# A change to a kernel

A Trainium2 kernel in raw Bass. Each change is traced through the code before it is run; then its result is given, and at the end why.

## The inputs

From the reference program:

~~~python
kernel_name = 'mk_sandwich_d1_jaxref_r8_e04fa8'
_drawn_inputs = setup_inputs
def setup_inputs(seed: int=0):
    np.random.seed(seed)
    _w = jnp.asarray
    def _L0_attn_setup():
        import jax, jax.numpy as jnp
        import numpy as np
        DIM = 256
        HIDDEN = 256
        HEADS = 4
        HD = HIDDEN // HEADS
        EPS = 1e-06
        BATCH = 4
        SEQ = 256
        key = jax.random.key(seed)
        k0, k1, k2, k3 = jax.random.split(key, 4)
        s = 0.02
        x = jax.random.normal(k0, (BATCH, SEQ, DIM), dtype=jnp.float32)
        W_in = jax.random.normal(k1, (HIDDEN, DIM), dtype=jnp.float32) * s
        W_gate = jax.random.normal(k2, (4 * HIDDEN, HIDDEN), dtype=jnp.float32) * s
        b_gate = jnp.zeros((4 * HIDDEN,), dtype=jnp.float32)
        rms_w = jnp.ones((HD,), dtype=jnp.float32)
        W_out = jax.random.normal(k3, (DIM, HIDDEN), dtype=jnp.float32) * s
        return {'x': x, 'W_in': W_in, 'W_gate': W_gate, 'b_gate': b_gate, 'rms_w': rms_w, 'W_out': W_out}
    _L0_attn_in = _L0_attn_setup()
    def _L0_ffn_setup():
        import jax, jax.numpy as jnp
        import numpy as np
        ALPHA = 1.702
        LIMIT = 7.0
        TOP_K = 4
        B, S, H = (1, 128, 256)
        E, D = (16, 256)
        key = jax.random.key(seed)
        ks = jax.random.split(key, 7)
        s = 0.02
        return {'hidden_states': jax.random.normal(ks[0], (B, S, H), dtype=jnp.float32), 'router_weight': jax.random.normal(ks[1], (E, H), dtype=jnp.float32) * s, 'router_bias': jax.random.normal(ks[2], (E,), dtype=jnp.float32) * s, 'gate_up_proj': jax.random.normal(ks[3], (E, H, 2 * D), dtype=jnp.float32) * s, 'gate_up_proj_bias': jax.random.normal(ks[4], (E, 2 * D), dtype=jnp.float32) * s, 'down_proj': jax.random.normal(ks[5], (E, D, H), dtype=jnp.float32) * s, 'down_proj_bias': jax.random.normal(ks[6], (E, H), dtype=jnp.float32) * s}
    _L0_ffn_in = _L0_ffn_setup()
    _d = {'L0_attn_x': _L0_attn_in['x'], 'L0_attn_W_in': _L0_attn_in['W_in'], 'L0_attn_W_gate': _L0_attn_in['W_gate'], 'L0_attn_b_gate': _L0_attn_in['b_gate'], 'L0_attn_rms_w': _L0_attn_in['rms_w'], 'L0_attn_W_out': _L0_attn_in['W_out'], 'L0_ffn_router_weight': _L0_ffn_in['router_weight'], 'L0_ffn_router_bias': _L0_ffn_in['router_bias'], 'L0_ffn_gate_up_proj': _L0_ffn_in['gate_up_proj'], 'L0_ffn_gate_up_proj_bias': _L0_ffn_in['gate_up_proj_bias'], 'L0_ffn_down_proj': _L0_ffn_in['down_proj'], 'L0_ffn_down_proj_bias': _L0_ffn_in['down_proj_bias']}
    _x0 = _d['L0_attn_x']
    _d['L0_attn_x'] = jax.random.normal(jax.random.fold_in(jax.random.key(seed), 1), (16, 256, 256), dtype=_x0.dtype)
    del _x0
    return _d
def setup_inputs(seed=0):
    import zlib
    import numpy as np
    out = dict(_drawn_inputs(seed))
    spreads = {'L0_attn_b_gate': (0.0, 0.1), 'L0_attn_rms_w': (1.0, 0.2)}
    factors = {}
    for name, (base, spread) in spreads.items():
        noise = np.random.default_rng([zlib.crc32(name.encode()), seed]).standard_normal(out[name].shape)
        drawn = base * np.exp(spread * noise) if base else spread * noise
        out[name] = jnp.asarray(drawn.astype(out[name].dtype))
    for name, factor in factors.items():
        out[name] = (out[name] * factor).astype(out[name].dtype)
    return out
~~~

## The kernel

This version passes the check below. Parts that the changes do not touch are left out, as marked.

~~~python
import concourse.bass as bass
from concourse import mybir
from contextlib import ExitStack
import math
import numpy as np
P = 128
BATCH, SEQ, DIM = 16, 256, 256
TOKENS = BATCH * SEQ
HEADS, HD = 4, 64
PAIRS = 2
KT = DIM // P
BLK = 512
BT = BLK // P
NBLK = TOKENS // BLK
# ... lines 15 to 17 left out
E, TOPK, FF = 16, 4, 256
# ... lines 19 to 21 left out
ZROWS = TOKENS * TOPK
TILES = (ZROWS + E * (P - 1)) // P
UN = 8
YU = 12
ARENA = 15136
MU = 16
NB = 3
NX = 3
A_LAG, D_LAG = 3, 4
HELD = 12
EARLY = 48
PADS_AT = 24
EARLY_AT = 4
# ... lines 35 to 41 stand in the diff
LN_EPS, RMS_EPS = 1e-5, 1e-6
MAGIC = float(0x5F1FFFF9)
ROOT_A, ROOT_B = 0.375 * 0.703952253, 0.375 * 0.703952253 * 2.38924456
SUMS = 2
PART = 1024
PARTS_GU, PARTS_DN = E * KT * 2 * FF // PART, E * KT * DIM // PART
PARTS = PARTS_GU + PARTS_DN
GU0 = PARTS_DN + 1
SLOTS = PARTS + 2
# ... lines 51 to 57 stand in the diff
X_BITS, A_BITS = 11, 9
C_IDENT, C_HALF, C_IOTA, C_BASE, C_DEST, C_SEL = 0, 128, 130, 146, 162, 178
C_PAD = C_SEL + 8 * P
C_SPARE = C_PAD + 2 * E
C_LEN = C_SPARE + 2 * SPARE
DUMP0 = TOKENS
B_TRI, B_ONE = 0, 128
B_LEN = 256
def constants():
    c = np.zeros((P, C_LEN), np.float32)
    p = np.arange(P)
    c[:, C_IDENT:C_IDENT + P] = np.eye(P)
    c[:, C_HALF:C_HALF + 2] = (p[:, None] // HD) == np.arange(2)
# ... lines 71 to 99 left out
def build(nc, x, w_in, w_gate, b_gate, rms_w, w_out, w_router, b_router, w_gu, b_gu, w_dn, b_dn,
# ... lines 101 to 108 left out
    with ctx:
# ... lines 110 to 133 left out
        PS = ctx.enter_context(nc.psum_tensor("PS", [P, 8, 512], f32))
# ... lines 135 to 140 left out
        def cut(n, parts=P):
            lo = at[0]
            at[0] += n
            assert at[0] <= ARENA
# ... lines 145 to 156 left out
        x2T = yn_flat.rearrange("p (k t) -> p k t", k=KT)
        WoT = cut(PAIRS * DIM).rearrange("p (k g) -> p k g", k=PAIRS)
        WrT = cut(KT * E).rearrange("p (k g) -> p k g", k=KT)
# ... lines 160 to 180 left out
        sT = [W[0:E, (SUMS * NBLK * PART + g * BLK):(SUMS * NBLK * PART + (g + 1) * BLK)] for g in range(NBLK)]
        z, z2 = [[W[:, n * PART:(n + 1) * PART].rearrange("p (u d) -> p u d", u=BT) for n in range(a * NBLK, (a + 1) * NBLK)]
                 for a in range(SUMS)]
        sat = [0]
        def tiny(n, dt=f32, parts=P):
            lo = sat[0]
            sat[0] += n
            assert sat[0] <= 1024
            v = small[0:parts, lo:lo + n]
            return v if dt == f32 else v.bitcast(dt)
        bG = tiny(CHUNKS)
        rmsw = tiny(1)
        r_sub = tiny(E)
        mv1 = tiny(NTILE * 2).rearrange("p (j s) -> p j s", s=2)
        r1 = tiny(NTILE)
        nv, na, nb_, ny = tiny(NTILE), tiny(NTILE), tiny(NTILE), tiny(NTILE)
        st2 = tiny(BT * 6).rearrange("p (j s) -> p j s", s=6)
        mv2 = tiny(BT * 2).rearrange("p (j s) -> p j s", s=2)
        mv3 = tiny(BT * 2).rearrange("p (j s) -> p j s", s=2)
        mr1 = tiny(NTILE)
        rs = tiny(BT + BT * HEADS + BT)
        r2, mr2, mr3 = tiny(BT), tiny(BT), tiny(BT)
        rT = tiny(P, parts=BT * HEADS)
        top = tiny(BT * 8).rearrange("p (j s) -> p j s", s=8)
        topi = tiny(BT * 8, u32).rearrange("p (j s) -> p j s", s=8)
        logit = PS[:, 7, 0:BT * E].rearrange("p (j s) -> p j s", s=E)
        wexp = tiny(BT * E).rearrange("p (j s) -> p j s", s=E)
        wsum = tiny(BT)
        dest = K[:, C_DEST:C_DEST + BT]
        st4 = tiny(2 * BT * 6).rearrange("p (j s) -> p j s", s=6)
        mv4 = tiny(2 * BT * 2).rearrange("p (j s) -> p j s", s=2)
        r4, mr4 = [[tiny(2 * BT) for _ in range(2)] for _ in range(2)]
        slot = [tiny(BT * TOPK, i32) for _ in range(2)]
        cnt_i = tiny(E, i32)
        ends, rise = tiny(E), tiny(E)
        taken = tiny(E + 1)
        from_row, row_sum = tiny(1), tiny(1)
        cols = tiny(2)
        ssq = tiny(PARTS)
        peak, peak_all, expo = tiny(1), tiny(1), tiny(1, i32)
        w_scale = [tiny(1), tiny(1)]
        gu_one, gu_inv, act_scale, y_inv = tiny(1), tiny(1), tiny(1), tiny(1)
# ... lines 223 to 229 left out
        before = sb("before", [P, E], bf16)
# ... lines 231 to 238 left out
        blk_in = [sem(f"blk_in{b}") for b in range(NBLK)]
# ... lines 240 to 252 left out
        x2_ready, x2T_mm, x2T_ready = sem("x2_ready"), sem("x2T_mm"), sem("x2T_ready")
        log_mm, wdiff, wexp_ready = sem("log_mm"), sem("wdiff"), sem("wexp_ready")
        chosen_ready, rank_mm, before_ready = sem("chosen_ready"), sem("rank_mm"), sem("before_ready")
        slot_ready = sem("slot_ready")
        rows_sent = [sem(f"rows_sent{b}") for b in range(2)]
        v_link = sem("v_link")
# ... lines 259 to 268 left out
        z2_in = [sem(f"z2_in{n}") for n in range(NBLK)]
# ... lines 270 to 276 left out
        def steps(step):
            for s in range(NBLK + 2):
                step(s)
# ... lines 280 to 285 left out
        def held(table, top, eng, first, n):
            _, values = nc.values_load_multi_w_load_instructions(
                table[0:1, ds(first, n)], engines=[eng], min_val=0, max_val=top,
# ... lines 289 to 294 left out
        def tiles(step, eng=None, name=None):
            known = []
            for j in range(TILES + D_LAG):
# ... lines 298 to 302 left out
                if name:
                    step(j, known[j] if j < TILES else None, known[j - D_LAG] if j >= D_LAG else None)
                else:
                    step(j)
# ... lines 307 to 312 left out
        def on(s0, lag):
            return 0 <= s0 - lag < NBLK
        @block.sync
        def _(sp):
# ... lines 317 to 327 left out
            sp.dma_start(WrT[:, 0, :], w_router[:, 0, :]).then_inc(s_w, 16)
            sp.dma_start(WrT[0:P - 1, 1, :], w_router[0:P - 1, 1, :]).then_inc(s_w, 16)
            sp.dma_start(WrT[P - 1:P, 1, :], b_router[P - 1:P, :]).then_inc(s_w, 16)
# ... lines 331 to 334 left out
            sp.dma_start(r_sub, w_router[P - 1:P, KT - 1, :].to_broadcast([P, E])).then_inc(s_w, 16)
# ... lines 336 to 361 left out
            for b in range(XRING + 1, NBLK):
                ring_x(b)
            sp.wait_ge(zero_ready, 1)
            for a in range(SUMS):
                sp.dma_start(sums[a][0:TOKENS, :].rearrange("(n p) d -> p n d", p=P),
                             zero[:, :].unsqueeze(1).to_broadcast([P, NTILE, DIM])).then_inc(zero_sent, 16)
            spare = routed[PAD0:PAD0 + SPARE * P, :].rearrange("(k p) d -> p k d", p=P)
            sp.dma_start(spare[:, :, 0:ROW - 2], K[:, C_PAD - DIM:C_SPARE - 2].unsqueeze(1).to_broadcast([P, SPARE, ROW - 2])).then_inc(pad_sent, 16)
            sp.dma_start(spare[:, :, ROW - 2:ROW], K[:, C_SPARE:C_LEN].rearrange("p (k d) -> p k d", d=2)).then_inc(pad_sent, 16)
            for t in range(NBLK - XRING, NBLK):
# ... lines 372 to 377 left out
            sp.wait_ge(gate_mm, NBLK * CHUNKS)
            rows_at, pairs_at = [], []
            for j in range(TILES):
                h, at, left = part(j)
                if at == 0:
# ... lines 383 to 385 left out
                    for lane in range(2):
                        sp.wait_ge(rows_sent[lane], 16 * (BT * TOPK // 2) * (NBLK if h else EARLY_AT + 1))
                if len(rows_at) == j:
                    top = PAD0 + (SPARE - 1) * P
                    rows_at += held(tab_row[h], top, mybir.EngineType.SP, at, min(HELD, left))
                    pairs_at += held(tab_m[h], top * (ROW // 2) + DIM // 2 + E - 1, mybir.EngineType.SP, at, min(HELD, left))
# ... lines 392 to 402 left out
            for g in range(NBLK):
                sp.dma_start(z[g], sums[0][BLK * g:BLK * (g + 1), :].rearrange("(u p) d -> p u d", p=P)).then_inc(blk_in[g], 16)
                sp.dma_start(z2[g], sums[1][BLK * g:BLK * (g + 1), :].rearrange("(u p) d -> p u d", p=P)).then_inc(z2_in[g], 16)
            sp.wait_ge(out_sent, 16 * NBLK)
        @block.tensor
        def _(pe):
            mm = nc.tensor.matmul
            pe.wait_ge(s_gate, 16 * 2)
            for n in range(2):
                for m in range(KT):
                    for k in range(KT):
                        last = mm(PS[:, 2 * n + m, :], WiT[:, k, m * P:(m + 1) * P],
                                  WgT[:, k, n * 512:(n + 1) * 512], start=(k == 0), stop=(k == KT - 1))
                    last.then_inc(wc_mm, 1)
            def keep_busy(count, bank):
                for _ in range(count):
                    mm(PS[:, bank, 0:B_LEN], triB, KB[:, :], start=True, stop=True)
            def transposes_x(t):
                pe.wait_ge(xn_ready, t + 1)
                for k in range(KT):
                    for j in range(BT):
                        last = nc.tensor.transpose(PS[:, k, j * P:(j + 1) * P], xn[:, j, k * P:(k + 1) * P], ident)
                    last.then_inc(xT_mm, 1)
            def gates(t, c):
                if t or c >= 2:
                    pe.wait_ge(gate_act, 8 * t + (c - 1))
                for k in range(KT):
                    if c == 0:
                        pe.wait_ge(xT_ready, 2 * t + (k + 1))
                    last = mm(PS[:, 2 + c % 2, :], WcT[:, k, c * P:(c + 1) * P], xT[:, k, :],
# ... lines 433 to 440 stand in the diff
                        last = mm(PS[:, 6, HEADS * j + 2 * q:HEADS * j + 2 * q + 2], csq[:, q, j * P:(j + 1) * P],
                                  K[:, C_HALF:C_HALF + 2], start=True, stop=True)
                last.then_inc(ms_mm, 1)
            def rms_transpose(t):
                pe.wait_ge(rms_ready, t + 1)
                nc.tensor.transpose(PS[0:BT * HEADS, 6, P:2 * P], rs[:, BT:BT + BT * HEADS], ident).then_inc(rT_mm, 1)
# ... lines 447 to 454 stand in the diff
                        lo = C_SEL + (j * PAIRS + q) * P
                        last = mm(PS[:, 4 + q, j * P:(j + 1) * P], K[0:BT * HEADS, lo:lo + P], rT,
                                  start=True, stop=True)
                last.then_inc(rb_mm, 1)
            def out_product(t):
                pe.wait_ge(h_ready, t + 1)
                for j in range(BT):
                    for q in range(PAIRS):
                        last = mm(PS[:, 4 + j // 2, (j % 2) * DIM:(j % 2 + 1) * DIM], hT[:, q, j * P:(j + 1) * P],
                                  WoT[:, q, :], start=(q == 0), stop=(q == PAIRS - 1))
                last.then_inc(y_mm, 1)
            def transposes_x2(t):
                pe.wait_ge(x2_ready, t + 1)
                for k in range(KT):
                    for j in range(BT):
                        last = nc.tensor.transpose(PS[:, k, j * P:(j + 1) * P], x2[:, j, k * P:(k + 1) * P], ident)
# ... lines 471 to 477 stand in the diff
                pe.wait_ge(x2T_ready, 2 * t + 2)
                for j in range(BT):
                    for k in range(KT):
                        last = mm(PS[:, 7, E * j:E * (j + 1)], x2T[:, k, j * P:(j + 1) * P], WrT[:, k, :],
                                  start=(k == 0), stop=(k == KT - 1))
                last.then_inc(log_mm, 1)
            def ranks(t):
                pe.wait_ge(chosen_ready, t + 1)
                pe.wait_ge(before_ready, t + 1)
                R = PS[:, 7, 256:256 + BT * E].rearrange("p (j e) -> p j e", e=E)
                if t == EARLY_AT:
                    mm(PS[:, 7, 448:448 + E], oneB, before[:, :], start=True, stop=False)
                    mm(PS[:, 7, 448:448 + E], oneB, chosen[:, 0, :], start=False, stop=False)
                    for j in range(1, BT):
                        mm(PS[:, 7, 448:448 + E], oneB, chosen[:, j, :], start=False, stop=(j == BT - 1))
                mm(R, triB, chosen[:, :, :], start=True, stop=False)
                mm(R, oneB, before[:, :].unsqueeze(1).to_broadcast([P, BT, E]), start=False, stop=False)
                for j in range(BT - 1):
                    last = mm(R[:, j + 1:BT, :], oneB,
                              chosen[:, j:j + 1, :].to_broadcast([P, BT - 1 - j, E]),
                              start=False, stop=(j == BT - 2))
                last.then_inc(rank_mm, 1)
            def peaks(n):
                pe.wait_ge(peak_ready, n + 1)
                nc.tensor.transpose(PS[:, 7, 320:320 + P], spread, ident).then_inc(peak_mm, 1)
            def table_rows(h):
                pe.wait_ge(cols_ready, h + 1)
                n = LATE if h else EARLY
                for i in range(2):
                    last = mm(PS[0:1, 2, P + i * P:P + i * P + n], cols[:, i:i + 1], K[:, C_IDENT:C_IDENT + n],
                              start=True, stop=True)
                last.then_inc(tab_mm, 1)
            def step(s):
                new, mid, old = on(s, 0), on(s, 1), on(s, 2)
                for c in range(CHUNKS):
                    if (s, c) == (NBLK, 2):
# ... lines 514 to 539 stand in the diff
            transposes_x(0)
            pe.wait_ge(kb_ready, 1)
            steps(step)
            pe.wait_ge(low_done, PARTS)
            def row_transposes(j):
                pe.wait_ge(x_in[j % UN], 16 * (j // UN + 1))
                if j >= 1:
                    pe.wait_ge(xq_ready, j)
                for k in range(2 * KT):
                    last = nc.tensor.transpose(xT16[:, k * P:(k + 1) * P], xrow[j % UN][:, k * P:(k + 1) * P], ident16[:, :])
                last.then_inc(x_mm, 1)
            def gate_up(j, e):
                acc = PS[:, acc_bank(j), :]
# ... lines 553 to 556 left out
                for k in range(KT):
                    hi, lo = [w[:, h * PART + k * 2 * FF:h * PART + (k + 1) * 2 * FF] for h in range(2)]
                    mm(acc, xq[j % NX][:, k, :], hi, start=(k == 0), stop=False)
                    mm(acc, xq[j % NX][:, k, :], lo, start=False, stop=False)
                    last = mm(acc, xq[j % NX][:, KT + k, :], hi, start=False, stop=(k == KT - 1))
# ... lines 562 to 568 left out
            def down(j, e):
# ... lines 570 to 574 left out
                for k in range(KT):
                    hi, lo = [w[:, h * PART // 2 + k * DIM:h * PART // 2 + (k + 1) * DIM] for h in range(2)]
                    mm(acc, ah[j % 2][:, k, :], hi, start=(k == 0), stop=False)
                    mm(acc, ah[j % 2][:, k, :], lo, start=False, stop=False)
                    last = mm(acc, al[j % 2][:, k, :], hi, start=False, stop=(k == KT - 1))
                last.then_inc(y2_mm, 1)
            def tile_step(j, new, old):
# ... lines 582 to 585 left out
                if j >= D_LAG:
                    down(j - D_LAG, old)
                if j < TILES:
                    gate_up(j, new)
                if j == COUNT_AT:
                    pe.wait_ge(before_ready, NBLK + 1)
                    mm(PS[:, 2, 0:E], oneB, before[:, :], start=True, stop=True).then_inc(cnt_mm, 1)
# ... lines 593 to 603 left out
            def biases(g):
# ... lines 605 to 607 left out
                for u in range(BT):
                    last = mm(PS[:, 2 * (g % 3) + u // 2, (u % 2) * DIM:(u % 2 + 1) * DIM],
# ... lines 610 to 615 left out
            for g in range(NBLK):
                biases(g)
                if g + 2 < NBLK:
                    transpose_weights(g + 2)
        @block.scalar
        def _(act):
# ... lines 622 to 652 left out
            def norm_x1(t):
                act.wait_ge(r3_ready, t + 1)
                if t:
                    act.wait_ge(lo_ready, t)
                for j in range(BT):
                    last = nc.scalar.activation(x2[:, j, 0:DIM - 1], block_x(t)[:, j, 0:DIM - 1],
                                                ACT.Identity, bias=mr3[:, j:j + 1], scale=rs[:, j:j + 1])
                last.then_inc(x2_ready, 1)
            def row_high(t):
                if t < 2:
                    act.wait_ge((bias_out, nrow_out)[t], 16)
                act.wait_ge(x2_ready, t + 1)
                if t >= 2:
                    for lane in range(2):
                        act.wait_ge(rows_sent[lane], 16 * (BT * TOPK // 2) * (t - 1))
                copy(rows16[t % 2][:, :, 0:DIM], x2, scale=float(2 ** X_BITS)).then_inc(hi_ready, 1)
            def square(t):
                act.wait_ge(cell_ready, t + 1)
                if t:
                    act.wait_ge(y_mm, t)
                nc.scalar.activation(csq, cell, ACT.Square).then_inc(csq_ready, 1)
            def rms_row(t):
                act.wait_ge(rT_mm, t + 1)
                copy(rT, PS[0:BT * HEADS, 6, P:2 * P]).then_inc(rT_ready, 1)
            def tanh_c(t):
                act.wait_ge(cn_ready, t + 1)
                nc.scalar.activation(cn, cn, ACT.Tanh, scale=rmsw).then_inc(tanh_ready, 1)
            def norm_y(t):
                act.wait_ge(r2_ready, t + 1)
                if t:
                    act.wait_ge(log_mm, t)
                for j in range(BT):
                    last = nc.scalar.activation(yn[:, j, :], PS[:, 4 + j // 2, (j % 2) * DIM:(j % 2 + 1) * DIM],
                                                ACT.Identity, bias=mr2[:, j:j + 1], scale=r2[:, j:j + 1])
                last.then_inc(yn_ready, 1)
            def evac_x2(t):
                for k in range(KT):
                    act.wait_ge(x2T_mm, 2 * t + (k + 1))
                    copy(x2T[:, k, :], PS[:, k, :]).then_inc(x2T_ready, 1)
            def weights_exp(t):
                act.wait_ge(wdiff, t + 1)
                nc.scalar.activation(wexp, wexp, ACT.Exp).then_inc(wexp_ready, 1)
# ... lines 695 to 714 left out
            def weight_work(s, c):
                for n, at in enumerate(SQUARE_AT):
                    if at == (s, c):
                        squares(n)
                for n, at in enumerate(CONV_DN + CONV_GU):
                    if at == (s, c):
                        high(n)
            def step(s):
                new, mid, old = on(s, 0), on(s, 1), on(s, 2)
                for c in range(CHUNKS):
                    if c == 4 and old:
                        evac_x2(s - 2)
                    if c == 4 and mid:
                        tanh_c(s - 1)
                    if c == 0 and mid:
                        square(s - 1)
# ... lines 731 to 733 left out
                    if new:
                        gate_chunk(s, c)
                    if c == CHUNKS - 1 and mid:
                        norm_y(s - 1)
                    if c == CHUNKS - 1 and old:
                        row_high(s - 2)
                    if c == 1 and on(s, -1):
                        act.wait_ge(r1_ready, (1, 2, 3, 3, 3, 4, 5, 6)[s + 1])
                        norm_x(s + 1)
                    if c == 3 and mid:
                        rms_row(s - 1)
                    if c == 3 and old:
                        norm_x1(s - 2)
# ... lines 747 to 757 stand in the diff
                    act.wait_ge(gu_mm, j + 1 - NX)
                copy(xq[j % NX].rearrange("p k t -> p (k t)"), xT16).then_inc(xq_ready, 1)
            def tile_step(j):
                if j + 1 < TILES:
                    evac_row(j + 1)
                if 0 <= j - A_LAG < TILES:
                    t = j - A_LAG
                    act.wait_ge(aT_mm, t + 1)
                    copy(ah[t % 2], PS[:, 4 + t % 2, 0:FF].rearrange("p (k t) -> p k t", k=KT),
                         scale=act_scale).then_inc(ah_ready, 1)
                if j >= D_LAG:
                    t = j - D_LAG
                    u = t % YU
# ... lines 771 to 792 left out
            for g in range(NBLK):
                norm_z(g)
                if g + 4 < NBLK:
                    evac_weights(g + 4)
        @block.gpsimd
        def _(pool):
# ... lines 799 to 802 left out
            def scatter(t):
                b = t % 2
                per = BT * TOPK // 2
                pool.wait_ge(slot_ready, t + 1)
# ... lines 807 to 815 left out
            for e in range(E):
# ... lines 817 to 819 left out
                pool.dma_start(W[:, (GU0 + 1 + e) * PART:(GU0 + 2 + e) * PART].rearrange("p (k x) -> p k x", k=KT),
                               neg_mem[e:e + 1, :].unsqueeze(1).to_broadcast([P, KT, 2 * FF]),
                               accum_op=ALU.add).then_inc(minus_done, 16)
            for t in range(NBLK - 1):
                scatter(t)
            def last_row(jk):
                t = NBLK - 1
                if jk == 0:
                    pool.wait_ge(slot_ready, t + 1)
# ... lines 829 to 844 left out
            pool.wait_ge(x1_sent, 16 * NBLK)
            for g in range(NBLK):
# ... lines 847 to 849 left out
        def _(dve):
# ... lines 851 to 882 left out
            v.tensor_tensor(WrT[:, 0, :], WrT[:, 0, :], r_sub, ALU.subtract).then_inc(wr_ready, 1)
            v.tensor_tensor(WrT[0:P - 1, 1, :], WrT[0:P - 1, 1, :], r_sub[0:P - 1, :], ALU.subtract).then_inc(wr_ready, 1)
# ... lines 885 to 897 left out
            def scan(t):
                dve.wait_ge(gate_act, 8 * t + 4)
                L(v.tensor_tensor(g_i, g_i, g_c, ALU.mult))
                dve.sem_inc(u_ready, 1)
                dve.wait_ge(f_ready, t + 1)
                for q in range(PAIRS):
                    for b in range(BLK // SEQ):
                        w = slice(b * SEQ, (b + 1) * SEQ)
                        last = v.tensor_tensor_scan(cell[:, q, w], g_f[:, q, w], g_i[:, q, w], 0.0,
                                                    ALU.mult, ALU.add)
                last.then_inc(cell_ready, 1)
# ... lines 909 to 917 left out
            def residual(t):
                dve.wait_ge(yn_ready, t + 1)
                L(v.tensor_tensor(block_x(t), block_x(t), yn, ALU.add))
                stats(lambda j: block_x(t)[:, j, :], mv3, LN_EPS)
            def block_norms(t, mid, old, ahead):
                if not old:
                    L(v.memset(nv[:, 0:BT], 1.0))
                if ahead:
                    L(v.tensor_scalar(nv[:, BT + BT * HEADS:2 * BT + BT * HEADS], mv1[:, BT * ahead:BT * (ahead + 1), 1],
                                      LN_EPS, None, ALU.add))
                if mid:
                    dve.wait_ge(ms_mm, t + 1)
                    L(v.tensor_scalar(nv[:, BT:BT + BT * HEADS], PS[:, 6, 0:BT * HEADS], 1.0 / HD, RMS_EPS,
                                      ALU.mult, ALU.add))
                    def done(ins):
                        ins.then_inc(rms_ready, 1)
                        dve.wait_ge(rms_ready, t + 1)
                    w = BT + BT * HEADS + (BT if ahead else 0)
                    newton(w, rs[:, 0:w], done)
                else:
                    newton(BT, rs[:, 0:BT])
                if old:
                    v.scalar_tensor_tensor(mr3, mv3[:, :, 0], -1.0, rs[:, 0:BT], ALU.mult, ALU.mult).then_inc(r3_ready, 1)
                if ahead:
                    n = slice(BT * ahead, BT * (ahead + 1))
                    L(v.tensor_copy(r1[:, n], rs[:, BT + BT * HEADS:2 * BT + BT * HEADS]))
                    v.scalar_tensor_tensor(mr1[:, n], mv1[:, n, 0], -1.0, r1[:, n], ALU.mult, ALU.mult).then_inc(r1_ready, 1)
            def y_stats(t):
                dve.wait_ge(y_mm, t + 1)
                stats(lambda j: PS[:, 4 + j // 2, (j % 2) * DIM:(j % 2 + 1) * DIM], mv2, 4 * LN_EPS)
            def y_norm(done=r2_ready):
                a, b, y, x = na[:, 0:BT], nb_[:, 0:BT], ny[:, 0:BT], nv[:, 0:BT]
                L(v.tensor_scalar(y.bitcast(i32), x.bitcast(i32), -0.5, MAGIC, ALU.mult, ALU.add))
                L(v.tensor_tensor(a, y, y, ALU.mult))
                L(v.scalar_tensor_tensor(b, a, -ROOT_A, x, ALU.mult, ALU.mult))
                L(v.scalar_tensor_tensor(y, b, ROOT_B, y, ALU.add, ALU.mult))
                L(v.tensor_tensor(a, y, y, ALU.mult))
                L(v.scalar_tensor_tensor(b, a, 64.0 / 9, x, ALU.mult, ALU.mult))
                L(v.scalar_tensor_tensor(a, b, -10.0 / 3, b, ALU.add, ALU.mult))
                L(v.scalar_tensor_tensor(r2, a, 5.0, y, ALU.add, ALU.mult))
                v.scalar_tensor_tensor(mr2, mv2[:, :, 0], -1.0, r2, ALU.mult, ALU.mult).then_inc(done, 1)
            def scale_cell(t):
                dve.wait_ge(rb_mm, t + 1)
                v.tensor_tensor(cn, cell, PS[:, 4:6, :], ALU.mult).then_inc(cn_ready, 1)
            def hidden(t):
                dve.wait_ge(tanh_ready, t + 1)
                v.scalar_tensor_tensor(hT, g_o[t % 2], 1.0, cn, ALU.add, ALU.mult).then_inc(h_ready, 1)
            JK = [P, BT, TOPK, E]
            def choose(t):
                dve.wait_ge(log_mm, t + 1)
                for j in range(BT):
                    last = v.max(top[:, j, :], logit[:, j, :])
                L(last, True)
                for j in range(BT):
                    last = v.max_index(topi[:, j, :], top[:, j, :], logit[:, j, :])
                L(last)
                v.tensor_tensor(wexp, logit, top[:, :, 0:1].to_broadcast([P, BT, E]), ALU.subtract).then_inc(wdiff, 1)
                L(v.tensor_tensor(oh[:, :, :, :], K[:, C_IOTA:C_IOTA + E].unsqueeze(1).unsqueeze(1).to_broadcast(JK),
                                  topi[:, :, 0:TOPK].unsqueeze(3).to_broadcast(JK), ALU.is_equal))
                with nc.allow_low_precision("counts up to four are exact in bfloat16"):
                    v.tensor_reduce(chosen[:, :, :], oh[:, :, :, :].rearrange("p j k e -> p j e k"), AX,
                                    ALU.add).then_inc(chosen_ready, 1)
            def row_low(t):
                dve.wait_ge(hi_ready, t + 1)
                v.scalar_tensor_tensor(rows16[t % 2][:, :, DIM:2 * DIM], x2, float(2 ** X_BITS),
                                       rows16[t % 2][:, :, 0:DIM], ALU.mult, ALU.subtract).then_inc(lo_ready, 1)
            def row_tails(t):
                Wb = Wd[:, ds(BT * t, BT), :]
                tails = rows[t % 2][:, :, DIM:ROW].rearrange("p j (e two) -> p j e two", two=2)
                v.tensor_scalar(tails[:, :, :, 0].bitcast(i32), dest.unsqueeze(2).to_broadcast([P, BT, E]),
                                float(BLK * t), None, ALU.add)
                dve.wait_ge(wexp_ready, t + 1)
                dve.wait_ge(chosen_ready, t + 1)
                L(v.tensor_tensor(wexp, wexp, chosen[:, :, :], ALU.mult))
                L(v.tensor_reduce(wsum, wexp, AX, ALU.add))
                L(v.reciprocal(wsum, wsum))
                L(v.tensor_tensor(Wb, wexp, wsum.unsqueeze(2).to_broadcast([P, BT, E]), ALU.mult))
                L(v.tensor_scalar(tails[:, :, :, 1], Wb, 0.5, None, ALU.mult))
            def slots(t):
                dve.wait_ge(rank_mm, t + 1)
                L(v.tensor_tensor(slot_e[:, :, :], PS[:, 7, 256:256 + BT * E].rearrange("p (j e) -> p j e", e=E),
                                  K[:, C_BASE:C_BASE + E].unsqueeze(1).to_broadcast([P, BT, E]), ALU.add))
                if t == EARLY_AT:
                    L(v.tensor_copy(cnt_i, PS[:, 7, 448:448 + E]))
                L(v.tensor_tensor(prod[:, :, :, :], oh[:, :, :, :],
                                  slot_e[:, :, :].unsqueeze(2).to_broadcast(JK), ALU.mult))
                with nc.allow_low_precision("one term of a sum is not zero, and it is an integer"):
                    v.tensor_reduce(slot[t % 2].rearrange("p (j k) -> p j k", k=TOPK), prod[:, :, :, :], AX,
                                    ALU.add).then_inc(slot_ready, 1)
                L(v.tensor_reduce(mstep[:, :], chosen[:, :, :].rearrange("p j e -> p e j"), AX, ALU.add))
                v.tensor_tensor(before[:, :], before[:, :], mstep[:, :], ALU.add).then_inc(before_ready, 1)
            def peak_row(which):
                lo, hi = ((0, PARTS_GU), (PARTS_GU, PARTS))[which]
                dve.wait_ge(squared, 1 + (PARTS_DN if which else PARTS))
                L(v.tensor_reduce(peak, ssq[:, lo:hi], AX, ALU.max))
                v.tensor_copy(spread, peak.to_broadcast([P, P])).then_inc(peak_ready, 1)
# ... lines 1014 to 1037 left out
            lows = [0]
            def low():
                n = lows[0]
                lows[0] += 1
                dve.wait_ge(high_done, n + 1)
                hi, lo = halves(order(n))
                e = 2 if order(n) >= PARTS_GU else 1
                v.scalar_tensor_tensor(lo, source(order(n)).rearrange("p (e x) -> p e x", e=e), w_scale[e - 1],
                                       hi, ALU.mult, ALU.subtract).then_inc(low_done, 1)
            def table_cols(h):
# ... lines 1048 to 1050 left out
                if h:
                    L(v.tensor_tensor(full, full, taken[:, 0:E], ALU.subtract))
# ... lines 1053 to 1067 left out
            def left_over():
# ... lines 1069 to 1071 left out
                L(v.tensor_tensor(taken[:, 1:E], ends[:, 1:E], ends[:, 0:E - 1], ALU.subtract))
                L(v.tensor_tensor(rise, taken[:, 1:E + 1], taken[:, 0:E], ALU.subtract))
# ... lines 1074 to 1076 left out
            def table_ints(h):
                n = LATE if h else EARLY
                row_at, e_at = [PS[0:1, 2, P + i * P:P + i * P + n] for i in range(2)]
                dve.wait_ge(tab_mm, h + 1)
                v.tensor_copy(tab_e[h][:, :], e_at)
                L(v.tensor_scalar(e_base[:, 0:n], e_at, float(DIM // 2), None, ALU.add))
                v.tensor_copy(tab_row[h][:, :], row_at)
                v.scalar_tensor_tensor(tab_m[h][:, :], row_at, float(ROW // 2), e_base[:, 0:n], ALU.mult,
                                       ALU.add).then_inc(tab_ready, 1)
            def step(s):
                mid, old = on(s, 1), on(s, 2)
                if mid:
                    scan(s - 1)
                if s == 1:
                    peak_row(1)
                if s == 4:
                    scales(0)
                if old:
# ... lines 1095 to 1101 stand in the diff
                    dve.wait_ge(blk_in[ahead], 16)
                    stats_x(ahead)
                if mid or old:
                    block_norms(s - 1, mid, old, ahead)
                if s == 1:
# ... lines 1107 to 1147 stand in the diff
                                       act_scale, ah[j % 2], ALU.mult, ALU.subtract).then_inc(al_ready, 1)
            def tile_step(j):
                if 0 <= j - A_LAG < TILES:
                    a_low(j - A_LAG)
                if j < TILES:
                    b = j % NB
                    acc = PS[:, acc_bank(j), :]
                    dve.wait_ge(sg_ready, j + 1)
                    L.send(v.tensor_scalar(up[j % 2], acc[:, FF:2 * FF], gu_hi, gu_lo, ALU.min, ALU.max))
                    L(v.scalar_tensor_tensor(glu[j % 2], sg[b], 1.0, acc[:, 0:FF], ALU.add, ALU.mult))
                    v.scalar_tensor_tensor(act_[b], glu[j % 2], glu_hi, up[j % 2], ALU.min, ALU.mult).then_inc(act_ready, 1)
                if j == COUNT_AT:
                    dve.wait_ge(cnt_mm, 1)
# ... lines 1161 to 1163 left out
                if j == COUNT_AT + 3:
                    table_ints(1)
# ... lines 1166 to 1190 left out
            for p in range(NBLK // 2):
# ... lines 1192 to 1227 left out
~~~

## The check

Each version is built for the chip and then run in the instruction-level simulator with its race detector on. The run must end, and the outputs must be finite and agree with the reference within bounds. A version can fail by a data race, a semaphore race, a deadlock, NaN or inf, wrong values, a read of memory that it has not written, or a refusal by the build. The simulator fills memory that was never written with NaN and refuses most reads of bytes that still belong to an earlier tile.

## Change 1, to the kernel above

~~~diff
--- before.py
+++ after.py
@@ -35,7 +35,6 @@
 COUNT_AT = 8
 LATE = TILES - EARLY
 SPARE = TILES - ZROWS // P
-STEADY = 4
 LIMIT, ALPHA = 7.0, 1.702
 GLU_TOP = LIMIT * (1.0 + math.tanh(LIMIT * ALPHA / 2))
 EXP_LOW = 40
@@ -51,7 +50,7 @@
 XRING = 5
 CONV_DN = ((1, 4), (1, 6), (2, 2), (2, 4), (2, 6), (3, 2), (3, 4), (3, 6))
 CONV_GU = ((4, 4), (4, 6), (5, 2), (5, 4), (5, 6), (6, 2), (6, 4), (6, 6), (7, 2), (7, 4), (7, 6),
-           (8, 0), (8, 2), (8, 4), (8, 5), (8, 6))
+           (8, 0), (8, 1), (8, 2), (8, 3), (9, 0))
 SQUARE_AT = (((0, 4),) * 2 + ((0, 5),) * 2 + ((0, 6),) * 2 + ((0, 7),) * 2
              + ((1, 2), (1, 3), (1, 3), (1, 5), (1, 5), (1, 7), (1, 7))
              + ((2, 0),) + ((2, 4),) * 3 + ((2, 5),) + ((3, 0),) + ((3, 4),) * 3)
@@ -433,8 +432,7 @@
                               start=(k == 0), stop=(k == KT - 1))
                 last.then_inc(gate_mm, 1)
             def mean_square(t):
-                if not STEADY <= t + 1 < NBLK:
-                    keep_busy(8, 6)
+                keep_busy(8, 6)
                 pe.wait_ge(csq_ready, t + 1)
                 for j in range(BT):
                     for q in range(PAIRS):
@@ -447,8 +445,7 @@
             def rms_spread(t):
                 if t:
                     pe.wait_ge(yn_ready, t)
-                if not STEADY <= t + 1 < NBLK:
-                    keep_busy(6, 4)
+                keep_busy(6, 4)
                 pe.wait_ge(rT_ready, t + 1)
                 for q in range(PAIRS):
                     for j in range(BT):
@@ -471,7 +468,7 @@
                     last.then_inc(x2T_mm, 1)
             def logits(t):
                 if t:
-                    pe.wait_ge(slot_ready, t)
+                    pe.wait_ge(chosen_ready, t)
                 else:
                     pe.wait_ge(wr_ready, 2)
                     pe.wait_ge(scale_ready, 1)
@@ -514,26 +511,41 @@
                         table_rows(0)
                     if c == CHUNKS - 1 and on(s, -1):
                         transposes_x(s + 1)
-                    if 0 < s < STEADY and c == 0:
+                    if s and new and c == 0:
                         keep_busy(6, 6)
                     if new:
                         gates(s, c)
+                    if (s, c) == (NBLK, 1):
+                        keep_busy(24, 6)
                     if c == 1 and mid:
                         mean_square(s - 1)
                     if (s, c) in ((1, 2), (4, 0)):
                         peaks(s // 4)
+                    if (s, c) == (NBLK, 3):
+                        keep_busy(10, 3)
                     if c == 3 and mid:
                         rms_transpose(s - 1)
                     if c == 3 and mid:
                         rms_spread(s - 1)
                     if c == 3 and old:
                         transposes_x2(s - 2)
-                    if c == 4 and old:
-                        logits(s - 2)
-                    if c == 4 and mid:
-                        out_product(s - 1)
-                    if c == 6 and old:
-                        ranks(s - 2)
+                    if s < NBLK:
+                        if c == 4 and old:
+                            logits(s - 2)
+                        if c == 4 and mid:
+                            out_product(s - 1)
+                        if c == 6 and old:
+                            ranks(s - 2)
+                if s == NBLK:
+                    keep_busy(10, 3)
+                    out_product(NBLK - 1)
+                    logits(NBLK - 2)
+                    keep_busy(40, 3)
+                if s == NBLK + 1:
+                    ranks(NBLK - 2)
+                    keep_busy(6, 3)
+                    logits(NBLK - 1)
+                    ranks(NBLK - 1)
             pe.wait_ge(s_const, 32)
             pe.wait_ge(s_w, 16 * 8)
             pe.wait_ge(wc_copy, 4)
@@ -747,11 +759,34 @@
                     if c == 5 and old:
                         weights_exp(s - 2)
                     weight_work(s, c)
+            def next_to_last():
+                s = NBLK
+                square(s - 1)
+                rms_row(s - 1)
+                norm_x1(s - 2)
+                weight_work(s, 0)
+                tanh_c(s - 1)
+                evac_x2(s - 2)
+                for c in range(1, 4):
+                    weight_work(s, c)
+                row_high(s - 2)
+                norm_y(s - 1)
+            def last():
+                s = NBLK + 1
+                norm_x1(s - 2)
+                weights_exp(s - 3)
+                evac_x2(s - 2)
+                weight_work(s, 0)
+                weights_exp(s - 2)
+                row_high(s - 2)
             act.wait_ge(r1_ready, 1)
             norm_x(0)
             evac_x(0)
             act.wait_ge(half_b, 1)
-            steps(step)
+            for s in range(NBLK):
+                step(s)
+            next_to_last()
+            last()
             def evac_row(j):
                 act.wait_ge(x_mm, j + 1)
                 if j >= NX:
@@ -1095,7 +1130,7 @@
                     residual(s - 2)
                 if on(s, 3):
                     row_low(s - 3)
-                if s in (2, 3, 4, 5, 6, 7, 8):
+                if s in (2, 3, 4, 5, 6, 7):
                     low()
                 ahead = s + 2 if XRING <= s + 2 < NBLK else 0
                 if ahead:
@@ -1107,41 +1142,61 @@
                     scales(1)
                 if on(s, 3):
                     row_tails(s - 3)
-                if s in (2, 3, 5, 6, 7, 8):
+                if s in (2, 3, 5, 6, 7):
                     low()
-                if s == 8:
-                    low()
-                if s == NBLK + 1:
-                    slots(s - 3)
                 if mid:
                     scale_cell(s - 1)
                     if on(s, 3):
                         slots(s - 3)
                     hidden(s - 1)
-                if s == 8:
-                    low()
-                if s == NBLK:
-                    table_ints(0)
                 if old:
                     choose(s - 2)
-                if s in (1, 2, 3, 4, 5, 6, 7, 8):
+                if s >= 1:
                     low()
                 if mid:
                     y_stats(s - 1)
                     y_norm()
                 if s == 3:
                     peak_row(0)
-                if s == 8:
-                    low()
                 if s == EARLY_AT + 3:
                     table_cols(0)
                     left_over()
-                if s == NBLK + 1:
-                    row_low(s - 2)
-                    row_tails(s - 2)
-                    slots(s - 2)
-                    assert lows[0] == PARTS
-            steps(step)
+            def next_to_last():
+                s = NBLK
+                scan(s - 1)
+                residual(s - 2)
+                row_low(s - 3)
+                block_norms(s - 1, True, True, 0)
+                row_tails(s - 3)
+                low()
+                slots(s - 3)
+                scale_cell(s - 1)
+                low()
+                hidden(s - 1)
+                table_ints(0)
+                low()
+                low()
+                y_stats(s - 1)
+                y_norm()
+                row_low(s - 2)
+            def last():
+                s = NBLK + 1
+                residual(s - 2)
+                block_norms(s - 1, False, True, 0)
+                choose(s - 3)
+                low()
+                row_tails(s - 3)
+                slots(s - 3)
+                low()
+                choose(s - 2)
+                row_low(s - 2)
+                row_tails(s - 2)
+                slots(s - 2)
+                assert lows[0] == PARTS
+            for s in range(NBLK):
+                step(s)
+            next_to_last()
+            last()
             def a_low(j):
                 dve.wait_ge(ah_ready, j + 1)
                 v.scalar_tensor_tensor(al[j % 2], PS[:, 4 + j % 2, 0:FF].rearrange("p (k t) -> p k t", k=KT),
~~~

### Trace

1. The hunks, in order.
- H1: removes `STEADY`.
- H2: `CONV_GU` tail becomes (8,0),(8,1),(8,2),(8,3),(9,0); moves `high(n)`, `high_done`.
- H3, H4: `keep_busy(8, 6)` and `keep_busy(6, 4)` become unconditional; banks 6, 4.
- H5: `logits` waits on `chosen_ready >= t` in place of `slot_ready >= t`; bank 7.
- H6: PE `step`: more `keep_busy` on banks 6 and 3; new order for s = 8, 9.
- H7: ScalarE `next_to_last`, `last`.
- H8, H9: VectorE `low()` calls moved; `next_to_last`, `last`.

Numbers: NBLK = 4096/512 = 8, BT = 4, CHUNKS = 8 (from `8 * t` in `gate_act`), PARTS = 16 + 8 = 24.

2. H2, H8, H9 counts. `CONV_DN + CONV_GU` has 8 + 16 = 24 entries. ScalarE calls `weight_work(8, 0..3)` and `weight_work(9, 0)`, covering n = 19..23. `low()` calls for s < 8: six (2..7), five (2,3,5,6,7), seven (1..7) = 18; `next_to_last` 4, `last` 2. Total 24; the assert holds.

3. Deadlock in the tail? New sequences:
- PE s=8: busy, `mean_square(7)`, `table_rows(0)`, busy, `rms_transpose(7)`, `rms_spread(7)`, `transposes_x2(6)`, busy, `out_product(7)`, `logits(6)`, busy. s=9: `transposes_x2(7)` (c == 3, old), `ranks(6)`, busy, `logits(7)`, `ranks(7)`.
- VectorE lows n=18,19,20,21 at s=8 need `high_done` 19..22. high(18) ran at (7,6); high(19) precedes `tanh_c(7)`; high(20..22) follow `evac_x2(6)`, which needs `transposes_x2(6)`, which needs `norm_x1(6)`; all come before. `hidden(7)` precedes low(20), so `out_product(7)` is not held.
- `row_high(6)` needs `rows_sent` 16·8·5, scatters 0..4; `slots(4)` ran at s=7. `row_low(6)` follows it.
- `norm_y(7)` waits `log_mm >= 7`: `logits(6)` needs `chosen_ready >= 6` (`choose(5)`, s=7) and `x2T_ready >= 14`. Met.
- s=9: `norm_x1(7)` waits `lo_ready >= 7`, given by `row_low(6)` at s=8. `choose(6)` gives `wdiff` 7, `weights_exp(6)` comes second on ScalarE, `row_tails(6)` proceeds. `slots(6)` waits `rank_mm >= 7`: `ranks(6)` follows `transposes_x2(7)` (needs `norm_x1(7)`, needs `block_norms`, earlier on VectorE) and needs `chosen_ready >= 7`, `before_ready >= 7`. low(23) needs high(23), after `evac_x2(7)`. `logits(7)`, `choose(7)`, `weights_exp(7)`, `row_high(7)` (scatters 0..5), `ranks(7)` follow.

No cycle appears in the printed waits; the body of `high` is left out.

4. H5: what the old wait ordered. `logits(t)` writes `PS[:, 7, 0:64]`. `slots(t-1)` reads `PS[:, 7, 256:320]`, written by `ranks(t-1)`, all 128 partitions. `slot_ready >= t` placed the writes after that read. `chosen_ready >= t` places them only after `choose(t-1)`. The Trainium skill, "PSUM — Partial Sum Buffer", states that two engines on one bank and quadrant collide even at disjoint columns, so the guard must hold per bank. Does another wait still keep `logits(t)` away from `slots(t-1)`?

5. Steady steps, t = 1..5, s = t+2. PE order: `rms_spread(s-1)`, `transposes_x2(s-2)`, `logits(s-2)`, `out_product(s-1)`. VectorE order: `scale_cell(s-1)`, `slots(s-3)`, `hidden(s-1)`. Take t = 1, s = 3. `logits(1)` waits `chosen_ready >= 1`, met at s=2, and `x2T_ready >= 4`, from `evac_x2(1)`. ScalarE's waits before that: `csq`/`cell_ready >= 3` (scan(2)), `rT_mm >= 3` (after `rms_ready`, `block_norms`), `r3_ready >= 2`, `lo_ready >= 1` (`row_low(0)`). On VectorE all of these precede `row_tails(0)`, `low()`, `scale_cell(2)` and `slots(0)`. `evac_x2(s-2)` stands before `tanh_c(s-1)` at c == 4, so not even `cn_ready` is seen. The PE's own waits before `logits(1)` reach `rT_ready`, `x2_ready` and `gate_act` 8·3+3 for `gates(3, 4)`; that activation is issued after `tanh_c(2)`? No: `gate_act >= 27` counts chunks 0..2, issued before c == 4. The first PE wait that covers `slots(0)` is `h_ready >= 3` in `out_product(2)`, one call after `logits(1)`.

In the other direction, `slots(0)` waits `rank_mm >= 1` only, and `scale_cell(2)` `rb_mm >= 3`; nothing on `log_mm >= 2` until `choose(1)`. Lines 731 to 733 and the body of `gate_chunk` are left out. On the printed lines, the matmuls of `logits(1)` into bank 7 and the read of `PS[:, 7, 256:320]` in `slots(0)` are unordered. Both become free after `rms_spread(2)`, so they fall in the same window. The same holds for t = 2..5; at t = 5 `slots(4)` also reads `PS[:, 7, 448:464]`. The bytes are disjoint, so this is a bank conflict, first at s = 3.

6. Tail for H5. `logits(6)` follows `out_product(7)`, which waits `h_ready >= 8`; `hidden(7)` follows `slots(5)` on VectorE, behind the linked `L(...)` read. Closed. `logits(7)` at s=9: follows `ranks(6)` and `keep_busy(6, 3)`, waits `chosen_ready >= 7` and `x2T_ready >= 16`. `slots(6)` is released by `rank_mm >= 7`, that is by `ranks(6)`, and reads bank 7 while `logits(7)` may write it. No wait connects them: a second conflict. The `start=True` of `logits` clears bits only, so the rank data survive.

7. H3, H6, bank 6. `keep_busy` writes `PS[:, 6, 0:256]`. Readers: `block_norms(t)` of columns 0:16 and `rms_row(t)` of 128:256. `rms_spread(t)` waits `rT_ready >= t+1`, and `rms_transpose(t)` waits `rms_ready >= t+1`, both in the step before the next busy run at c == 0 or 1. For s=8, c=1 the readers for t=6 finished under those waits at s=7. At s=4, `peaks(1)` uses bank 7, not 6. Closed.

8. H4, bank 4. `keep_busy(6, 4)` stands after `pe.wait_ge(yn_ready, t)`; `norm_y(t-1)` follows `y_stats(t-1)` through `r2_ready`, and `scale_cell(t-1)` precedes `h_ready`. All readers of banks 4 and 5 are done.

9. Bank 3. The last reader is the activation of gate chunk (7,7). `keep_busy(10, 3)` at (8,3) follows `mean_square(7)`, which waits `csq_ready >= 8`; `square(7)` is issued after `gate_chunk(7, 7)` on ScalarE's strict FIFO. Later readers of bank 3 in the tile phase come after their own matmuls. No fault is seen.

10. Tail buffers. `yn` and `x2T` share `yn_flat`: `evac_x2(6)` follows `norm_x1(6)`, after `residual(6)`; `norm_y(7)` follows `log_mm >= 7`; `evac_x2(7)` follows `residual(7)`. `transposes_x2(7)` into banks 0, 1 follows `x2T_ready >= 14`. `choose(7)` rewrites `chosen` after `slots(6)`, which waited for `ranks(6)`. `ranks(7)` rewrites R after `chosen_ready >= 8`, after `slots(6)`. `row_low(6)` writes `rows16[0]` behind `row_high(6)`'s `rows_sent` wait. `wexp`: `choose(6)` follows `row_tails(5)`; `choose(7)` follows `row_tails(6)`. These hold.

11. Weighing. Counts agree, no wait cycle was found, and the added busy matmuls are guarded. The one fault is H5: `logits(t)` writes bank 7 with no order against the read in `slots(t-1)`, from s = 3 and again for `logits(7)` against `slots(6)`. The missing order is present on every schedule; the bytes differ, so values may stay right, and the failure expected is a report of a PSUM bank conflict between TensorE and VectorE.

Verdict before the run: it fails with a data race (chance of passing: 20 in 100).

### Result

The version failed with a data race.

~~~text
PsumBankConflict: PSUM bank conflict (core 0): PE WRITE(PS) and the earlier DVE READ(PS) both use PSUM bank 7, partitions 0-31, and nothing orders them: the earlier instruction is DVE instruction #231 and engine PE is only synchronized with DVE instructions through #220.
Prior Instruction I-18764 : DVE TensorTensor wait:S[rank_mm]>=1 out=[dt.float32@slot_e_set:[[64, 128], [1, 64]]] in=[dt.float32@PS_set+3840:[[4096, 128], [1, 64]], dt.float32@K_set+146:[[1264, 128], [0, 4], [1, 16]]] op=AluOpType.add  update:S[v_link]++1
Current Instruction I-2900 :  PE Matmult wait:S[x2T_ready]>=4 out=[dt.float32@PS_set+3584:[[4096, 128], [1, 16]]] in=[dt.float32@arena_set+12800:[[15136, 128], [1, 16]], dt.float32@arena_set+11264:[[15136, 128], [1, 128]]] start_tensor_calc=True stop_tensor_calc=False tile_size=(128, 128) tile_position=(0, 0) 
~~~

## Trying a fix

Step 5 found this fault. DVE instruction #231 is the bank 7 read in `slots(0)`; the PE write waiting `x2T_ready` >= 4 is `logits(1)`, with PE synchronized only through DVE #220. Restoring `slot_ready` >= t orders every pair, including step 6's `logits(7)` after `slots(6)`.

~~~diff
--- before.py
+++ after.py
@@ -469,5 +469,5 @@
             def logits(t):
                 if t:
-                    pe.wait_ge(chosen_ready, t)
+                    pe.wait_ge(slot_ready, t)
                 else:
                     pe.wait_ge(wr_ready, 2)
~~~

`slot_ready` follows the linked bank 7 reads in `slots(t-1)`, so the conflict closes at all steps. The risk is a new wait cycle: `slots(5)` precedes `hidden(7)`, so `logits(6)` is free; `slots(6)` needs `ranks(6)`, issued before `logits(7)`, and `weights_exp(6)`, which needs `logits(6)`. None closes. The reordered tail and the left-out body of `high` could still hide a second fault, but the printed waits hold. Chance of passing: 87 in 100.

The patched version passed the check.

The run confirms that restoring `slot_ready` clears the reported conflict and shows no deadlock in the reordered tail; the patched version was not run on a chip. The patch cures the fault by taking back the one faulty wait of the change. It gives up the overlap of `logits(t)` with `slots(t-1)`, `logits(7)` with `slots(6)` included. The body of `high` stays left out, as the forecast says.

## Why change 1 failed

The deciding rule comes from the Trainium skill, "PSUM — Partial Sum Buffer": two engines must be kept apart per bank and quadrant, even at disjoint columns. Before the change, the `slot_ready` wait in `logits` protected these lines, because `slots` raises it after its bank 7 reads.

A chip would be harmed whenever the two overlap: that page gives status 1004 and mostly wrong data for the colliding read, here the ranks that give the scatter slots.

The trace in hindsight. Steps 4 and 5 decided it and hold. The message settles step 5's open doubt: the left-out ScalarE lines and `gate_chunk` supply no order. The counts hold on recount: 18 + 4 + 2 = 24 `low()` calls, 8 + 16 = 24 `high` entries. Step 6's second conflict was never reported; the restored wait covers it too. Left-out lines carried step 3 (`high`, `scatter`), step 9 (`gate_chunk` as reader of bank 3, and `acc_bank` and `xT16` with the tile phase) and step 10 (the definition of `yn`); the patched version keeps that tail, and its pass supports them in the simulator only.

To carry over. When a wait before a matmul is swapped for a semaphore raised earlier, list every VectorE or ScalarE access to the same PSUM bank and quadrant, disjoint columns included, and confirm that each is still ordered against the matmul in the steady steps and in the reordered last steps.
